# A change to a kernel

A Trainium2 kernel in raw Bass. Each change is traced through the code before it is run; then its result is given, and at the end why.

## The inputs

From the reference program:

~~~python
kernel_name = 'mk_recurrent_d1_jaxref_r8_e1f749'
~~~

The reference program's inputs, by name, type and shape:

~~~text
L0_attn_hidden_states: float32 [4, 256, 512]
L0_attn_in_proj_w: float32 [18560, 512]
L0_attn_conv_w: float32 [10240, 1, 4]
L0_attn_conv_b: float32 [10240]
L0_attn_dt_bias: float32 [128]
L0_attn_D: float32 [128]
L0_attn_norm_w: float32 [8192]
L0_attn_out_proj_w: float32 [512, 8192]
L0_ffn_gate_w: float32 [16, 512]
L0_ffn_u: float32 [896, 512]
L0_ffn_g: float32 [896, 512]
L0_ffn_d: float32 [512, 896]
~~~

## The kernel

This version passes the check below. Parts that the changes do not touch are left out, as marked.

~~~python
from contextlib import ExitStack
import numpy as np
import concourse.bass as bass
from concourse import mybir
ALU = mybir.AluOpType
ACT = mybir.ActivationFunctionType
F32 = mybir.dt.float32
F32R = mybir.dt.float32r
U32 = mybir.dt.uint32
P = 128
T = 1024
H = 512
KT = H // P
NH, HD = 128, 64
G = 8
GH = NH // G
NTT = T // P
# ... lines 18 to 20 left out
NF = NE * FI // P
LO = 32
EPS = 1e-5
# ... lines 24 to 27 left out
NCP = NX * 5 + 2 * NJ
C_DV, C_NW = NX * 5, NX * 5 + NJ
# ... lines 30 to 42 left out
def is_last(g, half):
    return isinstance(g, int) and g == G - 1 and half == 1
def order_of(g, half):
    return LAST if is_last(g, half) else FILL if isinstance(g, int) and g < 0 else HALF
# ... lines 47 to 55 left out
def shifted(g, half, b, d):
    at = order_of(g, half).index(b) + d
# ... lines 58 to 60 left out
        before = (g, 0) if half == 1 else (-1, 1) if isinstance(g, int) and g == 0 else (g - 1, 1)
        return (*before, order_of(*before)[at])
    if at >= len(order_of(g, half)):
        if is_last(g, half):
            return None
        after = following(g, half)
# ... lines 67 to 90 left out
    before = (g, 0) if half == 1 else (-1, 1) if isinstance(g, int) and g == 0 else (g - 1, 1)
# ... lines 92 to 107 left out
def build(nc, hid, wstream, wdt, cparams, dtb, rw, consts, sel, out):
    with ExitStack() as ctx:
# ... lines 110 to 118 left out
        xT_hi = sb("xT_hi", [P, KT, T], F32R)
        xT_lo = sb("xT_lo", [P, KT, T], F32R)
        stg = sb("stg", [P, RING, H])
        w_hi = sb("w_hi", [P, RING, KT, P], F32R)
        w_lo = sb("w_lo", [P, RING, KT, P], F32R)
        wo_hi = sb("wo_hi", [P, NJ, H], F32R)
        wo_lo = sb("wo_lo", [P, NJ, H], F32R)
        yT_hi = sb("yT_hi", [P, NJ, H], F32R)
        yT_lo = sb("yT_lo", [P, NJ, H], F32R)
        acc = sb("acc", [P, NTT, H])
        xc = sb("xc", [P, NJ, H])
        decay = sb("decay", [P, NDEC, 4, 3 * P])
        xdt = sb("xdt", [P, 2, 4, P])
        part = sb("part", [P, 4, H])
        bc = sb("bc", [P, 2, H])
        gm = sb("gm", [P, 2, 2, 3 * P])
        conv = sb("conv", [P, 2, H])
        thx = sb("thx", [P, 2, H])
        thg = sb("thg", [P, 2, H])
        sq = sb("sq", [P, H])
        sqsum = sb("sqsum", [P, H])
        selr = sb("selr", [P, NF, P], F32R)
        rw2 = sb("rw2", [P, KT, 2 * NE], F32R)
        cst = sb("cst", [P, C_A])
        dtg = sb("dtg", [P, 2, 2, 4, GH])
        cpar = sb("cpar", [P, NCP])
        par = sb("par", [P, NCP])
        msq = sb("msq", [P, 4])
        rstd = sb("rstd", [P, 4])
        mhalf = sb("mhalf", [P, 4])
        st6 = sb("st6", [P, NTT, 6])
        mv2 = sb("mv2", [P, NTT, 2])
        ident = cst[:, C_ID:C_ID + P]
        tri3 = cst[:, C_TRI:C_TRI + 3 * P]
        ones = cst[:, C_TRI + P:C_TRI + P + 1]
        pj = [psum(f"pj{i}", [P, H]) for i in range(2)]
        pr = [psum(f"pr{i}", [P, H]) for i in range(4)]
        sc = psum("sc", [P, H])
        tb = psum("tb", [P, H])
# ... lines 158 to 164 stand in the diff
            msp ms rs o acc fin out outs""".split()
        S = {n: sem("s_" + n) for n in names}
        s_load = [sem(f"s_load{i}") for i in range(RING)]
        s_hid = [sem(f"s_hid{i}") for i in range(NTT)]
        s_gout = [sem(f"s_gout{i}") for i in range(4)]
        s_back = [sem(f"s_back{i}") for i in range(NTT)]
        s_dt = [sem(f"s_dt{i}") for i in range(2)]
        s_dec = [sem(f"s_dec{i}") for i in range(NDEC)]
        def f32(ap):
            return ap.bitcast(F32)
        def at(g, half, per, k):
            if isinstance(g, int):
                return max(g * (2 * per) + half * per + k, 0) + 1
            return g * (2 * per) + (half * per + k + 1)
        def oindex(g, k):
            return g * NJ + (NF + k)
        def landed(g, c):
            return g * (16 * GSEQ // RING) + 16 * (c // RING + 1)
        def slot(g, half, b):
            n = index(g, half, b) if isinstance(g, int) else index(0, half, b)
            return n % RING
        def bank(g, half, b):
            n = index(g, half, b) if isinstance(g, int) else index(0, half, b)
            return pj[n % 2]
        def w_dest(i, hi_lo):
            return (w_hi, w_lo)[hi_lo][:, i % RING].rearrange("p k c -> p (k c)")
        def of_half(g, half, m):
            return following(g, half) if m < NEXT else (g, half)
        def pair(g, half, n):
            return (*following(g, half), n - NJ) if n >= NJ else (g, half, n)
        def has_pair(g, half, n):
            return 0 <= n < (NJ if is_last(g, half) else 2 * NJ) and not (isinstance(g, int) and g < 0 and n < NJ)
        block = ctx.enter_context(nc.Block())
        scratch = decay[:, :, :, :].rearrange("p r q c -> p (r q c)")
        dtall, tmp1, tmp2 = scratch[:, 0:1024], scratch[:, 1024:2048], scratch[:, 5120:6144]
        dA = scratch[:, 4096:5120].rearrange("p (t h) -> p t h", t=NTT)
# ... lines 201 to 207 left out
        dt_raw = conv[:, 0:2, :]
# ... lines 209 to 213 left out
        le = rt[:, 0:128].rearrange("p (t e) -> p t e", t=NTT)
        mx8 = rt[:, 128:192].rearrange("p (t e) -> p t e", t=NTT)
        ix8 = rt[:, 192:256].rearrange("p (t e) -> p t e", t=NTT)
        ixf = rt[:, 256:320].rearrange("p (t e) -> p t e", t=NTT)
        den = rt[:, 320:328]
        rden = rt[:, 328:336]
        w2 = rt[:, 336:352].rearrange("p (t e) -> p t e", t=NTT)
        wr = rt[:, 352:480].rearrange("p (t e) -> p t e", t=NTT)
        wr1 = rt[:, 512:640].rearrange("p (t e) -> p t e", t=NTT)
        iota = rt[:, 496:512]
        gate_t = [bc[:, 0, :], bc[:, 1, :], conv[:, 0, :], conv[:, 1, :]] + [part[:, t, :] for t in range(4)]
# ... lines 225 to 227 left out
        def _(sp):
            for i in range(NTT):
                nc.sync.dma_start(acc[:, i, :], hid[i * P:(i + 1) * P, :]).then_inc(s_hid[i], 16)
# ... lines 231 to 235 left out
            nc.sync.dma_start(wdt_raw, wdt).then_inc(S["pw"], 16)
            nc.sync.dma_start(dtb_t, dtb).then_inc(S["tail"], 16)
            nc.sync.dma_start(a_t, consts[:, C_A:C_A + NH]).then_inc(S["tail"], 16)
            nc.sync.dma_start(iota, consts[:, C_IOTA:C_IOTA + NE]).then_inc(S["tail"], 16)
            nc.sync.dma_start(selraw, sel).then_inc(S["tail"], 16)
            nc.sync.dma_start(cpar[:, :], cparams[0]).then_inc(S["cpar"], 16)
            def load_first(s):
                before = FSEQ[s - RING]
                if before[0] == "o":
                    sp.wait_ge(S["ol"], before[2] + 1)
                else:
                    sp.wait_ge(S["wl"], before[1] * 2 * NF + before[2] + 1)
                nc.sync.dma_start(stg[:, s % RING, :], wstream[s]).then_inc(s_load[s % RING], 16)
            stores = [("w", 1, 10), ("w", 1, 12), ("x", 0, 0), ("x", 0, 2)]
            for s in range(RING, SEQ0):
                if FSEQ[s] == ("w", 1, 6):
                    sp.wait_ge(S["cs_c"], 3)
# ... lines 253 to 255 left out
                if FSEQ[s] == ("w", 1, 8):
                    sp.wait_ge(S["dtv"], CS + 2)
                    sp.wait_ge(S["cs_t"], 2)
                    nc.sync.dma_start(dt_scr, drg).then_inc(S["dt_scr"], 16)
                load_first(s)
                if FSEQ[s] in stores:
                    i = stores.index(FSEQ[s])
                    sp.wait_ge(S["fg"], i + 1)
                    nc.sync.dma_start(gate_scr[i * P:(i + 1) * P, :], part[:, i, :]).then_inc(s_gout[i], 16)
            sp.wait_ge(S["scr"], 2 * 16)
            sp.wait_ge(S["dt_scr"], 16)
            def load_piece(g, half, s, i):
                before = piece_before(g, half, s, i, RING)
                if before[0] == "o":
                    sp.wait_ge(S["ol"], oindex(before[1], before[3]) + 1)
                elif before[0] == "b":
                    sp.wait_ge(S["wl"], index(*before[1:]) + 1)
                elif FSEQ[before[1]][0] == "o":
                    sp.wait_ge(S["ol"], FSEQ[before[1]][2] + 1)
                else:
                    sp.wait_ge(S["wl"], FW.index(FSEQ[before[1]]) + 1)
# ... lines 277 to 282 left out
            def load_exponents(g, half, n):
                sp.wait_ge(S["y"], at(g, half, NJ, n - NDEC + 1))
                heads = slice(g * GH + 2 * n, g * GH + 2 * n + 2) if isinstance(g, int) else bass.ds(g * GH + 2 * n, 2)
# ... lines 286 to 288 left out
            def load_dt(g, half):
                sp.wait_ge(S["xdt"], at(g, half, NJ, -NJ))
                gs = slice(g, g + 1) if isinstance(g, int) else bass.ds(g, 1)
                sp.wait_ge(S["exp"], at(g, half, NJ, -NJ))
                src = dt_scr[:, gs, half, :].rearrange("p o x -> p (o x)")
                nc.sync.dma_start(dtg[:, half].rearrange("p k t h -> p (k t h)"), src).then_inc(s_dt[half], 16)
            def load_parameters(g):
                sp.wait_ge(S["cps"], 2 * g)
                nxt = cparams[bass.ds(g, 1)].rearrange("o p c -> (o p) c")
                nc.sync.dma_start(cpar[:, :], nxt).then_inc(S["cpar"], 16)
# ... lines 299 to 308 left out
                    load_dt(g + 1, 0)
                if s == 1 and half == 0:
                    load_dt(g, 1)
            load_dt(0, 0)
            load_dt(0, 1)
            for s in range(4, NJ):
                step(-1, 1, s)
            for s in range(4):
                step(0, 0, s)
            with nc.sync.Fori(0, G - 1) as g:
                for s in range(4, NJ):
                    step(g, 0, s)
                for s in range(NJ):
                    step(g, 1, s)
                for s in range(4):
                    step(g + 1, 0, s)
            for s in range(4, NJ):
                step(G - 1, 0, s)
            for s in range(NJ):
                step(G - 1, 1, s)
            for i in range(4):
                sp.wait_ge(s_gout[i], 16)
            def back(i):
                if i < 4:
                    nc.sync.dma_start(gate_t[i], gate_scr[i * P:(i + 1) * P, :]).then_inc(s_back[i], 16)
                nc.sync.dma_start(hid_t[i], hid[i * P:(i + 1) * P, :]).then_inc(s_back[i], 16)
            sp.wait_ge(S["bcp"], at(G - 1, 1, 1, 1))
            sp.wait_ge(S["silu"], at(G - 1, 1, NX, NX))
            sp.wait_ge(S["wl"], index(G - 1, 1, LAST[-1]) + 1)
            sp.wait_ge(S["ol"], oindex(G - 1, NJ))
            for t in range(4):
                back(t)
            for t in range(4):
                sp.wait_ge(S["y"], at(G - 1, 1, NJ, 5 if t < 3 else 6))
                back(4 + t)
            for n, i in enumerate(FINISH):
# ... lines 345 to 352 stand in the diff
        @block.tensor
        def _(pe):
            for name in "bcp xt y msp o".split():
                nc.tensor.sem_inc(S[name], 1)
            def product(dst, hi_w, lo_w, hi_x, lo_x, first, last):
                nc.tensor.matmul(dst, hi_w, hi_x, start=first, stop=False)
                nc.tensor.matmul(dst, hi_w, lo_x, start=False, stop=False)
                return nc.tensor.matmul(dst, lo_w, hi_x, start=False, stop=last)
            def channels(dst, i, half):
                tok = slice(half * H, (half + 1) * H)
                for k in range(KT):
                    mm = product(dst, w_hi[:, i % RING, k, :], w_lo[:, i % RING, k, :],
                                 xT_hi[:, k, tok], xT_lo[:, k, tok], k == 0, k == KT - 1)
                mm.then_inc(S["pr"], 1)
            def turn_tile(i):
                pe.wait_ge(S["xn"], i + 1)
                if i >= 4:
                    pe.wait_ge(S["xT_lo"], i - 3)
                for k in range(KT):
                    mm = nc.tensor.transpose(tbank[i % 4][:, k * P:(k + 1) * P], acc[:, i, k * P:(k + 1) * P], ident)
                mm.then_inc(S["xn_T"], 1)
            def router():
                pe.wait_ge(S["rwl"], 1)
                pe.wait_ge(S["xT_lo"], NTT)
                for i in range(2):
                    tok = slice(i * H, (i + 1) * H)
                    for k in range(KT):
                        nc.tensor.matmul((ob, pr[2])[i][0:2 * NE, :], rw2[:, k, :], xT_hi[:, k, tok],
                                         start=k == 0, stop=False)
                        mm = nc.tensor.matmul((ob, pr[2])[i][0:NE, :], rw2[:, k, 0:NE], xT_lo[:, k, tok],
                                              start=False, stop=k == KT - 1)
                    mm.then_inc(S["rt_q"], 1)
            def router_turn():
                pe.wait_ge(S["rt_c"], 2)
                for i in range(NTT):
                    mm = nc.tensor.transpose(tb[:, i * 2 * NE:(i + 1) * 2 * NE],
# ... lines 389 to 391 left out
            def steps_in():
                pe.wait_ge(S["wdt_lo"], 1)
                for i in range(2):
                    tok = slice(i * H, (i + 1) * H)
                    for k in range(KT):
                        mm = product((sc, pr[2])[i][:, :], wo_hi[:, 7, k * P:(k + 1) * P], wo_lo[:, 7, k * P:(k + 1) * P],
                                     xT_hi[:, k, tok], xT_lo[:, k, tok], k == 0, k == KT - 1)
                    mm.then_inc(S["pdt"], 1)
            def steps_turn():
                for i in range(2):
                    pe.wait_ge(S["dt_raw"], i + 1)
                    for t in range(4):
                        mm = nc.tensor.transpose((ob, sc)[i][:, t * P:(t + 1) * P], dt_raw[:, i, t * P:(t + 1) * P], ident)
                    mm.then_inc(S["dt_T"], 1)
            def expert_in(half, f, part):
                e, i = half * NF + f, 2 * f + part
                pe.wait_ge(S["wl"], half * 2 * NF + i + 1)
                if part == 0 and half == 0 and f == 0:
                    pe.wait_ge(S["xT_lo"], 4)
# ... lines 411 to 416 left out
            def expert_weights(half, f):
# ... lines 418 to 423 left out
                nc.tensor.matmul(tb[:, :], selr[:, f, :], wT[half], start=True, stop=True).then_inc(S["fw"], 1)
            def experts_out(half, t):
# ... lines 426 to 430 left out
                if i >= 2:
                    pe.wait_ge(S["fg"], i - 1)
# ... lines 433 to 436 left out
            def cumulate():
                pe.wait_ge(S["dtv"], CS)
                for i in range(NTT):
# ... lines 440 to 448 left out
            def cumulate_turn():
                pe.wait_ge(S["cs_c"], 2)
                for i in range(NTT):
# ... lines 452 to 455 left out
            def route():
                pe.wait_ge(S["rt_s"], 1)
                pe.wait_ge(S["dt_raw"], 2)
                for i in range(NTT):
                    mm = nc.tensor.transpose((tb[:, :], pr[2][:, :])[i // 4][0:NE, (i % 4) * P:(i % 4 + 1) * P],
# ... lines 461 to 464 left out
            pe.wait_ge(S["zero"], 1)
            for i in range(3):
                idle(H)
            pe.wait_ge(S["consts"], 16)
# ... lines 469 to 529 left out
            def bc_products(g, half):
                pe.wait_ge(S["silu"], at(g, half, NX, 2))
                before = (g, 0) if half == 1 else (g - 1, 1)
                pe.wait_ge(S["acc"], at(*before, 4, 3))
# ... lines 534 to 540 left out
            def x_turn(g, half, j):
# ... lines 542 to 544 left out
                for t in range(4):
                    mm = nc.tensor.transpose(tb[:, t * P:(t + 1) * P], xc[:, j, t * P:(t + 1) * P], ident)
                mm.then_inc(S["xt"], 1)
            def scan(g, half, j):
# ... lines 549 to 551 left out
                for b in range(2):
                    c0 = 2 * b * P
                    for h in range(2):
                        hd = slice(h * HD, (h + 1) * HD)
                        nc.tensor.matmul(sc[hd, c0:c0 + 2 * P], xdt[:, j % 2, 2 * b, hd],
                                         decay[:, j % NDEC, 2 * h + b, 0:2 * P], start=True, stop=False)
                    for h in range(2):
                        hd = slice(h * HD, (h + 1) * HD)
# ... lines 560 to 562 left out
            def square_sums(g, half):
                pe.wait_ge(S["sa"], at(g, half, NJ - 1, 0))
                pe.wait_ge(S["xdt"], at(g, half, NJ, 0 if isinstance(g, int) and g == G else 2))
                for t in range(4):
                    mm = nc.tensor.matmul(tb[:, t:t + 1], sqsum[:, t * P:(t + 1) * P], ones, start=True, stop=True)
# ... lines 568 to 573 left out
            def out_first(g, half, t):
# ... lines 575 to 578 left out
                pe.wait_ge(S["acc"], at(g, half, 4, t + 1))
                if t == 1 and not is_last(g, half):
# ... lines 581 to 596 left out
            def step(g, half, s, with_out=True):
# ... lines 598 to 605 left out
                if s == 5 and not is_last(g, half):
# ... lines 607 to 646 left out
        def _(act):
            for name in "tap tanh exp tg yhi sq".split():
                nc.scalar.sem_inc(S[name], 1)
            def turned(i):
                act.wait_ge(S["xn_T"], i + 1)
                nc.scalar.activation(xT_hi[:, :, i * P:(i + 1) * P],
                                     tbank[i % 4].rearrange("p (k t) -> p k t", k=KT), ACT.Copy
                                     ).then_inc(S["xT_hi"], 1)
            def split_first(s):
                kind, half, i = FSEQ[s]
                act.wait_ge(s_load[s % RING], 16 * (s // RING + 1))
                if kind == "o":
                    nc.scalar.activation(wo_hi[:, i, :], stg[:, s % RING, :], ACT.Copy).then_inc(S["oh"], 1)
                else:
# ... lines 661 to 663 left out
                    nc.scalar.activation(w_dest(n, 0), stg[:, s % RING, :], ACT.Copy).then_inc(S["wh"], 1)
            def expert_tanh(e):
# ... lines 666 to 668 left out
                nc.scalar.activation(thx[:, e % 2, :], fbank[e % 2][0], ACT.Tanh, scale=0.5).then_inc(S["fth"], 1)
            def expert_hi(e):
# ... lines 671 to 673 left out
                nc.scalar.activation(yT_hi[:, e % NF, :], xc[:, e % 8, :], ACT.Copy).then_inc(S["fhi"], 1)
            def out_tanh(i):
                act.wait_ge(S["fo"], i + 1)
                if i >= 2:
                    act.wait_ge(S["fg"], i - 1)
                nc.scalar.activation(thg[:, i % 2, :], (sc[:, :], ob[:, :])[i % 2], ACT.Tanh, scale=0.5).then_inc(S["fot"], 1)
# ... lines 680 to 683 left out
            nc.scalar.dma_start(cst[:, :], consts[:, 0:C_A]).then_inc(S["consts"], 16)
# ... lines 685 to 689 left out
            nc.scalar.activation(rw2[:, :, 0:NE], rw_raw3, ACT.Copy).then_inc(S["rwh"], 1)
# ... lines 691 to 701 left out
            act.wait_ge(S["pw"], 16)
            nc.scalar.activation(wo_hi[:, 7, :], wdt_raw, ACT.Copy).then_inc(S["wdt_hi"], 1)
            expert_tanh(2)
            split_first(FPOS[FSTEP[2][0]])
            for i in range(2):
                act.wait_ge(S["rt_q"], i + 1)
                nc.scalar.activation(logit_rows[:, i, :], (ob, pr[2])[i][0:2 * NE, :], ACT.Copy).then_inc(S["rt_c"], 1)
# ... lines 709 to 712 left out
            for i in range(2):
                act.wait_ge(S["pdt"], i + 1)
                nc.scalar.activation(dt_raw[:, i, :], (sc, pr[2])[i][:, :], ACT.Copy).then_inc(S["dt_raw"], 1)
# ... lines 716 to 718 left out
            act.wait_ge(S["wz"], 2)
            for i in range(2):
                src = (tb[0:NE, :], pr[2][0:NE, :])[i]
                nc.scalar.activation(wT[i][0:NE, :], src, ACT.Copy).then_inc(S["rt_hi"], 1)
# ... lines 723 to 725 left out
            nc.scalar.activation(tmp2, tmp1, ACT.Exp, scale=-1.0).then_inc(S["sp_e"], 1)
# ... lines 727 to 740 left out
            for i in range(3):
# ... lines 742 to 746 left out
                nc.scalar.activation(dst, src, ACT.Copy).then_inc(S["cs_c"], 1)
# ... lines 748 to 757 left out
            def split(g, half, s, i):
# ... lines 759 to 761 left out
                if p[0] == "o":
# ... lines 763 to 765 left out
                    nc.scalar.activation(wo_hi[:, k, :], stg[:, c % RING, :], ACT.Copy,
                                         scale=par[:, C_NW + k:C_NW + k + 1]).then_inc(S["oh"], 1)
                else:
                    act.wait_ge(S["pr"], index(*p[1:]) - (RING - 1))
                    nc.scalar.activation(w_dest(slot(*p[1:]), 0), stg[:, c % RING, :], ACT.Copy).then_inc(S["wh"], 1)
            def tap(g, half, m):
# ... lines 772 to 776 left out
                nc.scalar.activation(conv[:, m % 2, :], bank(g, half, ("x", m))[:, :], ACT.Identity,
                                     bias=par[:, 5 * m + 4:5 * m + 5], scale=par[:, 5 * m + 3:5 * m + 4]
# ... lines 779 to 783 left out
            def drops(g, half, n, late):
# ... lines 785 to 788 left out
                for h in range(2):
                    for b in range(2):
                        d = decay[:, n % NDEC, 2 * h + b, 2 * P if late else 0:3 * P if late else 2 * P]
                        ins = nc.scalar.activation(d, d, ACT.Relu, scale=-1.0,
# ... lines 793 to 795 left out
            def decays(g, half, n):
                act.wait_ge(S["drop"], g * (2 * NJ) + (half * NJ + n + 1))
                d = decay[:, n % NDEC]
                nc.scalar.activation(d, d, ACT.Exp, scale=-1.0).then_inc(S["exp"], 1)
            def gate_tanh(g, half, j):
                act.wait_ge(S["pr"], index(g, half, ("g", j)) + 1)
                act.wait_ge(S["yg"], at(g, half, NJ, j - 1))
                nc.scalar.activation(thg[:, j % 2, :], bank(g, half, ("g", j))[:, :], ACT.Tanh, scale=0.5
                                     ).then_inc(S["tg"], 1)
            def y_hi(g, half, j):
                act.wait_ge(S["yg"], at(g, half, NJ, j + 1))
                act.wait_ge(S["o"], at(g, half, NJ, -4 if j < 4 else 0))
                nc.scalar.activation(yT_hi[:, j, :], xc[:, j, :], ACT.Copy).then_inc(S["yhi"], 1)
# ... lines 809 to 831 left out
                    before = (g, 0) if half == 1 else (g - 1, 1)
                    y_hi(*before, NJ - 1)
                    square(*before, NJ - 1)
                if has_pair(g, half, s + 2):
                    drops(*pair(g, half, s + 2), 1)
                if mine:
                    tap(g, half, mine[0][1])
                if i < n:
                    split(g, half, s, i)
                    i += 1
                if has_pair(g, half, s + 2):
                    decays(*pair(g, half, s + 2))
                if mine:
                    x_tanh(*of_half(g, half, mine[0][1]), mine[0][1])
                for b in mine[1:]:
                    tap(g, half, b[1])
                while i < n:
                    split(g, half, s, i)
                    i += 1
                for b in mine[1:]:
                    x_tanh(*of_half(g, half, b[1]), b[1])
            for s in range(4, NJ):
                step(-1, 1, s, False)
                out_tanh(s)
            for s in range(5):
                step(0, 0, s, False)
            with nc.scalar.Fori(0, G - 1) as g:
                for s in range(5, NJ):
                    step(g, 0, s)
                for s in range(NJ):
                    step(g, 1, s)
                for s in range(5):
                    step(g + 1, 0, s)
            for s in range(5, NJ):
                step(G - 1, 0, s)
            for s in range(NJ):
# ... lines 868 to 873 stand in the diff
                nc.gpsimd.sem_inc(S[name], 1)
            nc.gpsimd.memset(zeros, 0.0).then_inc(S["zero"], 1)
            nc.gpsimd.memset(mhalf[:, :], -0.5).then_inc(S["xn_p"], 1)
            pool.wait_ge(S["xn_p"], 1)
            def deviation(i):
                pool.wait_ge(S["xn_v"], i + 1)
                nc.gpsimd.tensor_tensor(mv2[:, i, 1:2], mv2[:, i, 1:2], mhalf[:, 0:1], ALU.pow
                                        ).then_inc(S["xn_p"], 1)
            def split_lo(n_value, n, s):
                pool.wait_ge(S["wh"], n_value)
                nc.gpsimd.tensor_tensor(w_dest(n, 1), stg[:, s % RING, :], f32(w_dest(n, 0)), ALU.subtract
                                        ).then_inc(S["wl"], 1)
            for i in range(4):
                deviation(i)
            n = 0
            for s, (kind, half, i) in enumerate(FSEQ):
                if s == RING:
                    for t in range(4, NTT):
                        deviation(t)
                    for i in range(2):
                        nc.gpsimd.memset(f32(wT[i]), 0.0).then_inc(S["wz"], 1)
                if kind == "o":
                    pool.wait_ge(S["oh"], i + 1)
                    nc.gpsimd.tensor_tensor(wo_lo[:, i, :], stg[:, s % RING, :], f32(wo_hi[:, i, :]), ALU.subtract
                                            ).then_inc(S["ol"], 1)
                else:
                    split_lo(n + 1, n, s)
                    n += 1
                if s == 8:
                    pool.wait_ge(S["xn_T"], NTT)
                    nc.gpsimd.memset(acc[:, :, :], 0.0).then_inc(S["init"], 1)
            def split_low(g, half, s, i):
                p = pieces(g, half, s)[i]
                if p[0] == "b":
                    n = index(*p[1:])
                    split_lo(n + 1, slot(*p[1:]), load_number(g, half, s, i)[1])
            def inverse_rms(g, half):
                pool.wait_ge(S["ms"], at(g, half, 1, 1))
                pool.wait_ge(S["acc"], at(g, half, 4, 4))
                nc.gpsimd.tensor_tensor(rstd[:, :], msq[:, :], mhalf[:, :], ALU.pow).then_inc(S["rs"], 1)
            def gated(g, half, j):
                pool.wait_ge(S["u"], at(g, half, NJ, j + 1))
                pool.wait_ge(S["sg"], at(g, half, NJ, j + 1))
                nc.gpsimd.tensor_tensor(xc[:, j, :], xc[:, j, :], thg[:, j % 2, :], ALU.mult).then_inc(S["yg"], 1)
            def add_square(g, half, j):
                pool.wait_ge(S["sq"], at(g, half, NJ, j + 1))
                if j >= 2:
                    pool.wait_ge(S["sa"], at(g, half, NJ - 1, j - 1))
                nc.gpsimd.tensor_tensor(sqsum[:, :], sqsum[:, :], sq[:, :], ALU.add).then_inc(S["sa"], 1)
            def step(g, half, s, with_out=True):
                before = (g, 0) if half == 1 else (g - 1, 1)
                n = len(pieces(g, half, s))
                if n:
                    split_low(g, half, s, 0)
                if with_out and s == 0:
                    add_square(*before, NJ - 1)
                if with_out and s == 2:
                    inverse_rms(*before)
                if s >= 2 and has_pair(g, half, s):
                    add_square(g, half, s - 1)
                for i in range(1, n):
                    split_low(g, half, s, i)
                if has_pair(g, half, s):
                    gated(g, half, s)
            for s in range(4, NJ):
                step(-1, 1, s, False)
            for s in range(4):
                step(0, 0, s, False)
            with nc.gpsimd.Fori(0, G - 1) as g:
                for s in range(4, NJ):
                    step(g, 0, s)
                for s in range(NJ):
                    step(g, 1, s)
                for s in range(4):
                    step(g + 1, 0, s)
            for s in range(4, NJ):
                step(G - 1, 0, s)
            for s in range(NJ):
# ... lines 952 to 957 stand in the diff
                nc.vector.sem_inc(S[name], 1)
            nc.vector.sem_inc(S["acc"], 4)
            def tile_stats(i):
                dve.wait_ge(s_hid[i], 16)
                nc.vector.bn_stats(st6[:, i, :], acc[:, i, :]).then_inc(S["xn_st"], 1)
                dve.wait_ge(S["xn_st"], 2 * i + 1)
                nc.vector.bn_aggr(mv2[:, i, :], st6[:, i, :]).then_inc(S["xn_st"], 1)
                dve.wait_ge(S["xn_st"], 2 * i + 2)
                nc.vector.tensor_scalar(mv2[:, i, 1:2], mv2[:, i, 1:2], EPS, None, ALU.add).then_inc(S["xn_v"], 1)
            def tile_normalize(i):
                dve.wait_ge(S["xn_p"], i + 2)
                nc.vector.tensor_scalar(acc[:, i, :], acc[:, i, :], mv2[:, i, 0:1], mv2[:, i, 1:2],
                                        ALU.subtract, ALU.mult).then_inc(S["xn"], 1)
            def tile_lo(i):
                dve.wait_ge(S["xT_hi"], i + 1)
                sl = slice(i * P, (i + 1) * P)
                nc.vector.tensor_tensor(xT_lo[:, :, sl], tbank[i % 4].rearrange("p (k t) -> p k t", k=KT),
                                        f32(xT_hi[:, :, sl]), ALU.subtract).then_inc(S["xT_lo"], 1)
            def expert_gated(e):
                dve.wait_ge(S["fth"], e + 1)
                nc.vector.scalar_tensor_tensor(out=thx[:, e % 2, :], in0=thx[:, e % 2, :], scalar=1.0,
                                               in1=fbank[e % 2][0], op0=ALU.add, op1=ALU.mult).then_inc(S["fau"], 1)
                dve.wait_ge(S["fau"], 2 * e + 1)
                dve.wait_ge(S["pr"], 2 * e + 2)
                if e == 6:
                    dve.wait_ge(S["rt_p"], 1)
                if e >= 8:
                    dve.wait_ge(S["fhi"], e - 7)
                    dve.wait_ge(S["flo"], e - 7)
                nc.vector.tensor_tensor(xc[:, e % 8, :], thx[:, e % 2, :], fbank[e % 2][1], ALU.mult
                                        ).then_inc(S["fau"], 1)
            def expert_weighted(e):
                dve.wait_ge(S["fw"], e + 1)
                dve.wait_ge(S["fau"], 2 * e + 2)
                nc.vector.scalar_tensor_tensor(out=xc[:, e % 8, :], in0=xc[:, e % 8, :], scalar=0.5,
                                               in1=tb[:, :], op0=ALU.mult, op1=ALU.mult).then_inc(S["fh"], 1)
# ... lines 994 to 997 left out
            def gate_out(i):
# ... lines 999 to 1004 left out
                nc.vector.scalar_tensor_tensor(out=part[:, i % 4, :], in0=thg[:, i % 2, :], scalar=1.0,
                                               in1=(sc[:, :], ob[:, :])[i % 2], op0=ALU.add, op1=ALU.mult
                                               ).then_inc(S["fg"], 1)
            logits = tb[:, 0:NTT * 2 * NE].rearrange("p (t u e) -> p t u e", t=NTT, u=2)
            def router_exponents():
# ... lines 1010 to 1012 left out
                nc.vector.tensor_tensor(le, logits[:, :, 1], le, ALU.add).then_inc(S["rt_x"], 1)
                dve.wait_ge(S["rt_x"], 2)
                for i in range(NTT):
                    nc.vector.max(mx8[:, i, :], le[:, i, :]).then_inc(S["rt_x"], 1)
                dve.wait_ge(S["rt_x"], 10)
                nc.vector.tensor_tensor(le, le, mx8[:, :, 0:1].to_broadcast([P, NTT, NE]), ALU.subtract
                                        ).then_inc(S["rt_d"], 1)
            def router_weights():
                dve.wait_ge(S["rt_e"], 1)
                for i in range(NTT):
                    nc.vector.max(mx8[:, i, :], le[:, i, :]).then_inc(S["rt_x"], 1)
                dve.wait_ge(S["rt_x"], 18)
                for i in range(NTT):
                    nc.vector.max_index(ix8[:, i, :].bitcast(U32), mx8[:, i, :], le[:, i, :]).then_inc(S["rt_x"], 1)
                nc.vector.tensor_tensor(den, mx8[:, :, 0], mx8[:, :, 1], ALU.add).then_inc(S["rt_x"], 1)
# ... lines 1028 to 1031 left out
                nc.vector.tensor_tensor(w2, mx8[:, :, 0:2], rden.unsqueeze(2).to_broadcast([P, NTT, 2]), ALU.mult
                                        ).then_inc(S["rt_x"], 1)
                dve.wait_ge(S["tail"], 16 * 4)
                dve.wait_ge(S["rt_x"], 30)
                for j, dst in enumerate((wr, wr1)):
                    nc.vector.tensor_tensor(dst, iota.unsqueeze(1).to_broadcast([P, NTT, NE]),
                                            ixf[:, :, j:j + 1].to_broadcast([P, NTT, NE]), ALU.is_equal
                                            ).then_inc(S["rt_x"], 1)
                for j, dst in enumerate((wr, wr1)):
                    dve.wait_ge(S["rt_x"], 31 + j)
                    nc.vector.tensor_tensor(dst, dst, w2[:, :, j:j + 1].to_broadcast([P, NTT, NE]), ALU.mult
                                            ).then_inc(S["rt_x"], 1)
                dve.wait_ge(S["rt_x"], 34)
                nc.vector.tensor_tensor(wr, wr, wr1, ALU.add).then_inc(S["rt_s"], 1)
# ... lines 1046 to 1054 left out
            for i in range(5, NTT):
# ... lines 1056 to 1066 left out
            dve.wait_ge(S["wdt_hi"], 1)
            nc.vector.tensor_tensor(wo_lo[:, 7, :], wdt_raw, f32(wo_hi[:, 7, :]), ALU.subtract).then_inc(S["wdt_lo"], 1)
            dve.wait_ge(S["tail"], 16 * 4)
            nc.vector.tensor_copy(selr[:, :, :].rearrange("k f l -> k (f l)"), selraw).then_inc(S["selr"], 1)
            dve.wait_ge(S["cpar"], 16)
            nc.vector.tensor_scalar(par[:, 0:C_DV], cpar[:, 0:C_DV], 0.5, None, ALU.mult).then_inc(S["cps"], 1)
            nc.vector.tensor_copy(par[:, C_DV:NCP], cpar[:, C_DV:NCP]).then_inc(S["cps"], 1)
# ... lines 1074 to 1076 left out
            for i in range(2):
                dve.wait_ge(S["dt_T"], i + 1)
                nc.vector.tensor_tensor(dtall[:, 512 * i:512 * i + 512].rearrange("p (t h) -> p t h", t=4),
                                        (ob[:, :], sc[:, :])[i].rearrange("p (t h) -> p t h", t=4),
                                        dtb_t.unsqueeze(1).to_broadcast([P, 4, NH]), ALU.add).then_inc(S["z"], 1)
            dve.wait_ge(S["rt_hi"], 2)
            for i in range(2):
                nc.vector.tensor_tensor(wT[i][LO:LO + NE, :], (tb[0:NE, :], pr[2][0:NE, :])[i], f32(wT[i][0:NE, :]),
# ... lines 1085 to 1092 left out
            nc.vector.scalar_tensor_tensor(out=tmp2, in0=dtall, scalar=0.0, in1=tmp1, op0=ALU.max, op1=ALU.add
# ... lines 1094 to 1100 left out
            nc.vector.tensor_tensor(dA, tmp1.rearrange("p (t h) -> p t h", t=NTT),
                                    a_t.unsqueeze(1).to_broadcast([P, NTT, NH]), ALU.mult).then_inc(S["dtv"], 1)
# ... lines 1103 to 1138 left out
            def conv_parameters(g):
                dve.wait_ge(S["cpar"], 16 * g + 16)
                dve.wait_ge(S["tap"], at(g, 0, NX, 0))
                dve.wait_ge(S["conv"], at(g, 0, 3 * NX, 0))
                nc.vector.tensor_scalar(par[:, 0:C_DV], cpar[:, 0:C_DV], 0.5, None, ALU.mult).then_inc(S["cps"], 1)
            def channel_parameters(g):
                dve.wait_ge(S["u"], at(g, 0, NJ, 0))
                dve.wait_ge(S["ol"], oindex(g, 0))
                nc.vector.tensor_copy(par[:, C_DV:NCP], cpar[:, C_DV:NCP]).then_inc(S["cps"], 1)
            def taps(g, half, m):
# ... lines 1149 to 1154 left out
                for n in (1, 2, 3):
                    if n > 1:
                        dve.wait_ge(S["conv"], at(xg, xh, 3 * NX, 3 * m + n - 1))
                    nc.vector.scalar_tensor_tensor(out=y[:, :, n:], in0=x[:, :, 0:256 - n],
                                                   scalar=par[:, 5 * m + 3 - n:5 * m + 4 - n], in1=y[:, :, n:],
                                                   op0=ALU.mult, op1=ALU.add).then_inc(S["conv"], 1)
            def x_silu(g, half, m):
# ... lines 1162 to 1170 left out
                nc.vector.scalar_tensor_tensor(out=dst, in0=thx[:, m % 2, :], scalar=1.0, in1=conv[:, m % 2, :],
                                               op0=ALU.add, op1=ALU.mult).then_inc(S["silu"], 1)
            def mask_products(g, half):
                dve.wait_ge(S["bcp"], at(g, half, 1, 1))
                dve.wait_ge(S["w"], at(g, half, NJ, -NJ))
                for b in range(2):
                    nc.vector.tensor_tensor(gm[:, half, b, :], pr[1 + b][:, 0:3 * P], tri3, ALU.mult).then_inc(S["gm"], 1)
            def block_weights(g, half, n):
                dve.wait_ge(S["exp"], at(g, half, NJ, n + 1))
                if n == 0:
                    dve.wait_ge(S["gm"], at(g, half, 2, 2))
                d = decay[:, n % NDEC].rearrange("p (h b) c -> p h b c", h=2)
                nc.vector.tensor_tensor(d, d, gm[:, half].unsqueeze(1).to_broadcast([P, 2, 2, 3 * P]), ALU.mult
                                        ).then_inc(S["w"], 1)
            def x_times_dt(g, half, j):
                dve.wait_ge(S["xt"], at(g, half, NJ, j + 1))
                if j == 0:
                    dve.wait_ge(s_dt[half], 16 * g + 16)
                dve.wait_ge(S["y"], at(g, half, NJ, j - 1))
                dt = dtg[:, half, 0, :, 2 * j:2 * j + 2].unsqueeze(3).to_broadcast([P, 4, 2, HD])
                nc.vector.tensor_tensor(xdt[:, j % 2].rearrange("p t (h d) -> p t h d", h=2),
                                        tb[:, :].rearrange("p (t h d) -> p t h d", t=4, h=2), dt, ALU.mult
                                        ).then_inc(S["xdt"], 1)
            def gate_silu(g, half, j):
                dve.wait_ge(S["tg"], at(g, half, NJ, j + 1))
                nc.vector.scalar_tensor_tensor(out=thg[:, j % 2, :], in0=thg[:, j % 2, :], scalar=1.0,
                                               in1=bank(g, half, ("g", j))[:, :], op0=ALU.add, op1=ALU.mult
                                               ).then_inc(S["sg"], 1)
            def add_scan(g, half, j):
                dve.wait_ge(S["y"], at(g, half, NJ, j + 1))
                if j == 0:
                    dve.wait_ge(S["cps"], 2 * g + 2)
                nc.vector.scalar_tensor_tensor(out=xc[:, j, :], in0=xc[:, j, :], scalar=par[:, C_DV + j:C_DV + j + 1],
                                               in1=sc[:, :], op0=ALU.mult, op1=ALU.add).then_inc(S["u"], 1)
            def y_lo(g, half, j):
                dve.wait_ge(S["yhi"], at(g, half, NJ, j + 1))
                nc.vector.tensor_tensor(yT_lo[:, j, :], xc[:, j, :], f32(yT_hi[:, j, :]), ALU.subtract
                                        ).then_inc(S["ylo"], 1)
            def split_out_lo(g, half, s):
                for i, p in enumerate(pieces(g, half, s)):
                    if p[0] == "o":
                        k, c = p[3], load_number(g, half, s, i)[1]
                        dve.wait_ge(S["oh"], oindex(g, k) + 1)
                        nc.vector.scalar_tensor_tensor(out=wo_lo[:, k, :], in0=stg[:, c % RING, :],
                                                       scalar=par[:, C_NW + k:C_NW + k + 1], in1=f32(wo_hi[:, k, :]),
                                                       op0=ALU.mult, op1=ALU.subtract).then_inc(S["ol"], 1)
            def mean_square(g, half):
                dve.wait_ge(S["msp"], at(g, half, 1, 1))
                dve.wait_ge(S["rs"], at(g, half, 1, 0))
                nc.vector.tensor_scalar(msq[:, :], tb[:, 0:4], 1.0 / (GH * HD), 4.0 * EPS, ALU.mult, ALU.add
                                        ).then_inc(S["ms"], 1)
            def add_output(g, half, t):
                dve.wait_ge(S["o"], at(g, half, NJ, 4 + t + 1))
                dve.wait_ge(S["rs"], at(g, half, 1, 1))
                nc.vector.scalar_tensor_tensor(out=acc[:, 4 * half + t, :], in0=pr[t][:, :], scalar=rstd[:, t:t + 1],
                                               in1=acc[:, 4 * half + t, :], op0=ALU.mult, op1=ALU.add
                                               ).then_inc(S["acc"], 1)
            def step(g, half, s, with_out=True):
                before = (g, 0) if half == 1 else (g - 1, 1)
                mine = [b[1] for b in blocks(g, half, s) if b[0] == "x"]
                if half == 0 and s == 0 and not (isinstance(g, int) and g == 0):
                    channel_parameters(g)
                if half == 1 and s == 4 and not isinstance(g, int):
                    conv_parameters(g + 1)
                if with_out and s == 1 and half == 0:
                    mean_square(*before)
                if has_pair(g, half, s):
                    gate_silu(g, half, s)
                if has_pair(g, half, s + 1):
                    block_weights(*pair(g, half, s + 1))
                if mine:
                    taps(g, half, mine[0])
                if s == 5 and not is_last(g, half):
                    mask_products(*following(g, half))
                if has_pair(g, half, s + 1):
                    x_times_dt(*pair(g, half, s + 1))
                if has_pair(g, half, s):
                    add_scan(g, half, s)
                for m in mine[1:]:
                    taps(g, half, m)
                if s >= 1 and has_pair(g, half, s - 1):
                    y_lo(g, half, s - 1)
                if s == 0 and with_out:
                    y_lo(*before, NJ - 1)
                if mine:
                    x_silu(*of_half(g, half, mine[0]), mine[0])
                if with_out and s == 0 and half == 1:
                    mean_square(*before)
                if not (isinstance(g, int) and g < 0):
                    split_out_lo(g, half, s)
                if with_out and 2 <= s <= 5:
                    add_output(*before, s - 2)
                for m in mine[1:]:
                    x_silu(*of_half(g, half, m), m)
            def finish(n):
                i = FINISH[n]
                dve.wait_ge(s_back[i], 2 * 16 if i < 4 else 16)
                dve.wait_ge(S["acc"], at(G - 1, 0, 4, 4 + 4))
                nc.vector.scalar_tensor_tensor(out=acc[:, i, :], in0=acc[:, i, :], scalar=0.5, in1=gate_t[i],
# ... lines 1270 to 1284 stand in the diff
            for s in range(4):
                step(0, 0, s, False)
            for s in range(4, 7):
                step(0, 0, s, False)
            with nc.vector.Fori(0, G - 1) as g:
                step(g, 0, 7)
                for s in range(NJ):
                    step(g, 1, s)
                for s in range(7):
                    step(g + 1, 0, s)
            step(G - 1, 0, 7)
            for s in range(7):
                step(G - 1, 1, s)
            finish(0)
            finish(1)
            step(G - 1, 1, 7)
            finish(2)
            finish(3)
            y_lo(G - 1, 1, NJ - 1)
            finish(4)
            finish(5)
# ... lines 1306 to 1313 stand in the diff
    a = {k.removeprefix("L0_"): np.asarray(v) for k, v in inputs.items()}
    x = a["attn_hidden_states"].reshape(T, H)
    def contraction_tiles(w):
        return w.T.reshape(KT, P, -1).transpose(1, 0, 2).reshape(P, -1)
    w = a["attn_in_proj_w"]
    inner, gw = NH * HD, GH * HD
    wg, wx = w[:inner].reshape(G, NJ, P, H), w[inner:2 * inner].reshape(G, NJ, P, H)
    wb, wc, wdt = w[2 * inner:2 * inner + G * P], w[2 * inner + G * P:2 * inner + 2 * G * P], w[2 * inner + 2 * G * P:]
    wb, wc = wb.reshape(G, P, H), wc.reshape(G, P, H)
    wo = a["attn_out_proj_w"].T.reshape(G, NJ, P, H)
    fg, fu = a["ffn_g"].reshape(NF, P, H), a["ffn_u"].reshape(NF, P, H)
    fd = a["ffn_d"].T.reshape(NF, P, H)
    def block(g, half, b):
        if b[0] == "g":
            return contraction_tiles(wg[g, b[1]])
        g = g + half if b[1] < NEXT else g
        return contraction_tiles((wb[g], wc[g], *wx[g])[b[1]])
    stream = []
    for kind, _, i in FSEQ:
        if kind == "o":
            stream.append(fd[i])
        else:
            stream.append(contraction_tiles((fg, fu)[i % 2][i // 2]) if kind == "w" else block(-1, 1, ("x", i)))
    for half in [(-1, 1)] + [(g, half) for g in range(G) for half in range(2)]:
        for p in counted(*half):
            stream.append(wo[p[1], p[3]] if p[0] == "o" else block(*p[1:]))
    cw = np.concatenate([a["attn_conv_w"][:, 0, :], a["attn_conv_b"][:, None]], 1)
    cx, cb, cc = cw[:inner].reshape(G, NJ, P, 5), cw[inner:inner + G * P], cw[inner + G * P:]
    cp = np.concatenate([cb.reshape(G, 1, P, 5), cc.reshape(G, 1, P, 5), cx], 1)
    cp = cp.transpose(0, 2, 1, 3).reshape(G, P, NX * 5)
    dv = np.repeat(a["attn_D"], HD).reshape(G, NJ, P).transpose(0, 2, 1)
    nw = a["attn_norm_w"].reshape(G, NJ, P).transpose(0, 2, 1)
    arrays = {
        "hid": x,
        "wstream": np.stack(stream),
        "wdt": contraction_tiles(wdt),
# ... lines 1350 to 1352 left out
        "consts": constants(),
# ... lines 1354 to 1363 left out
~~~

## The check

Each version is built for the chip and then run in the instruction-level simulator with its race detector on. The run must end, and the outputs must be finite and agree with the reference within bounds. A version can fail by a data race, a semaphore race, a deadlock, NaN or inf, wrong values, a read of memory that it has not written, or a refusal by the build. The simulator fills memory that was never written with NaN and refuses most reads of bytes that still belong to an earlier tile. The race detector takes semaphore waits and drains, with what follows from them, as order. Queue order serves between TensorE's matmuls and transposes, except in the row-tile case below; on another engine it does not order a compute instruction's write after an earlier compute instruction's read, whatever the distance. It also counts as data races, when nothing orders them, two engines on one PSUM bank and 32-partition quadrant, reads included; two matmuls from different row tiles of one tiling mode into one bank and quadrant; and two Pool instructions in which different Q7 cores both read or both write the same 16 partitions, the cores being counted from each operand's start partition. A wait on an engine's compute instruction covers its earlier compute instructions. Most reads of SBUF or PSUM bytes last written under another tensor's name are refused, padding included.

## Change 1, to the kernel above

~~~diff
--- before.py
+++ after.py
@@ -158,7 +158,7 @@
         ob = pr[3]
         fbank = [[pj[0][:, :], pj[1][:, :]], [pr[0][:, :], pr[1][:, :]]]
         tbank = [tb[:, :], sc[:, :], ob[:, :], pr[2][:, :]]
-        names = """zero wz consts pw tail cpar xn_st xn_v xn_p xn xn_T xT_hi xT_lo wdt_hi wdt_lo pdt dt_raw dt_T z
+        names = """hg outp zero wz consts pw tail cpar xn_st xn_v xn_p xn xn_T xT_hi xT_lo wdt_hi wdt_lo pdt dt_raw dt_T z
             sp_a sp_e sp_l dtv cs_p cs_c cs_T cs_t scr dt_scr init frl rwh rwl rt_q rt_c rt_p rt_d rt_e rt_x rt_s rt_T
             rt_hi rt_lo selr fp fw fth fau fh fhi flo fo fot fg
             wh wl oh ol pr cps tap conv tanh silu bcp gm drop exp w xt xdt y u tg sg yg yhi sq sa ylo
@@ -345,8 +345,11 @@
                 if i < 4:
                     sp.wait_ge(S["fin"], 2 * n + 2)
                     nc.sync.dma_start(out[i * P:(i + 1) * P, :], acc[:, i, :]).then_inc(S["outs"], 16)
-            for t in range(4):
-                sp.wait_ge(S["out"], 2 * t + 2)
+            for t in (0, 1, 2, 3):
+                if t % 2 == 0:
+                    sp.wait_ge(S["outp"], t // 2 + 1)
+                else:
+                    sp.wait_ge(S["out"], (4, 6)[t // 2])
                 i = 4 + t
                 nc.sync.dma_start(out[i * P:(i + 1) * P, :], acc[:, i, :]).then_inc(S["outs"], 16)
             sp.wait_ge(S["outs"], 16 * NTT)
@@ -868,6 +871,9 @@
                 step(G - 1, 1, s)
             y_hi(G - 1, 1, NJ - 1)
             square(G - 1, 1, NJ - 1)
+            act.wait_ge(S["fg"], NTT)
+            for i in range(4, NTT):
+                nc.scalar.activation(gate_t[i], gate_t[i], ACT.Copy, scale=0.5).then_inc(S["hg"], 1)
         @block.gpsimd
         def _(pool):
             for name in "yg sa rs".split():
@@ -952,6 +958,10 @@
                 step(G - 1, 1, s)
             add_square(G - 1, 1, NJ - 1)
             inverse_rms(G - 1, 1)
+            for t in (0, 2):
+                i = 4 + t
+                pool.wait_ge(S["out"], (1, 0, 3)[t])
+                nc.gpsimd.tensor_tensor(acc[:, i, :], gate_t[i], acc[:, i, :], ALU.add).then_inc(S["outp"], 1)
         @block.vector
         def _(dve):
             for name in "conv silu gm w xdt u sg ylo ms acc".split():
@@ -1270,15 +1280,18 @@
                                                op0=ALU.mult, op1=ALU.mult).then_inc(S["fin"], 1)
                 dve.wait_ge(S["fin"], 2 * n + 1)
                 nc.vector.tensor_tensor(acc[:, i, :], acc[:, i, :], hid_t[i], ALU.add).then_inc(S["fin"], 1)
-            def finish_last(t):
+            def gate_last(t):
                 i = 4 + t
                 dve.wait_ge(S["o"], at(G - 1, 1, NJ, 4 + t + 1))
-                dve.wait_ge(S["rs"], at(G - 1, 1, 1, 1))
+                if t == 0:
+                    dve.wait_ge(S["rs"], at(G - 1, 1, 1, 1))
+                    dve.wait_ge(S["hg"], 4)
                 nc.vector.scalar_tensor_tensor(out=gate_t[i], in0=pr[t][:, :], scalar=rstd[:, t:t + 1], in1=gate_t[i],
                                                op0=ALU.mult, op1=ALU.mult).then_inc(S["out"], 1)
-                dve.wait_ge(S["out"], 2 * t + 1)
-                nc.vector.scalar_tensor_tensor(out=acc[:, i, :], in0=gate_t[i], scalar=0.5, in1=acc[:, i, :],
-                                               op0=ALU.mult, op1=ALU.add).then_inc(S["out"], 1)
+            def add_last(t, done):
+                i = 4 + t
+                dve.wait_ge(S["out"], done)
+                nc.vector.tensor_tensor(acc[:, i, :], gate_t[i], acc[:, i, :], ALU.add).then_inc(S["out"], 1)
             for s in range(4, NJ):
                 step(-1, 1, s, False)
                 gate_out(s)
@@ -1306,8 +1319,12 @@
             mean_square(G - 1, 1)
             finish(6)
             finish(7)
-            for t in range(4):
-                finish_last(t)
+            gate_last(0)
+            gate_last(1)
+            gate_last(2)
+            add_last(1, 2)
+            gate_last(3)
+            add_last(3, 5)
 def kernel(**inputs):
     import concourse.bacc as bacc
     from concourse.bass_utils import run_bass_kernel_spmd
~~~

### Trace

1. The diff, hunk by hunk.
- `names`: two new semaphores, `hg` and `outp`.
- Sync: the last four stores (`acc[:, 4..7, :]`) wait on `outp` 1 and 2 for t = 0, 2, and on `out` 4 and 6 for t = 1, 3.
- Scalar: after `square(G - 1, 1, NJ - 1)`, a wait for `fg` >= 8, then four in-place `ACT.Copy` with scale 0.5 on `gate_t[4..7]`, each adding 1 to `hg`.
- Pool: after `inverse_rms(G - 1, 1)`, additions into `acc[:, 4, :]` and `acc[:, 6, :]`, waiting `out` 1 and 3, incrementing `outp`.
- Vector: `finish_last` becomes `gate_last` (reads `pr[t]`, `rstd`, `gate_t[i]`, writes `gate_t[i]`) and `add_last` (adds into `acc`).
- Vector tail: order gate 0, 1, 2, add 1, gate 3, add 3.

2. Count `out`. Its increments come only from Vector, and it is not in the list pre-incremented by `nc.vector.sem_inc(S[name], 1)`. gate_last(0) makes 1, gate_last(1) 2, gate_last(2) 3, add_last(1, 2) 4, gate_last(3) 5, add_last(3, 5) 6. `add_last(1, 2)` waits for 2, which covers gate 1; `add_last(3, 5)` waits for 5, which covers gate 3. Sync waits 4 for t = 1 and 6 for t = 3, each the increment of the matching addition. The counts agree.

3. Pool. `(1, 0, 3)[t]` gives 1 for t = 0 and 3 for t = 2, the increments of gate_last(0) and gate_last(2). The wait covers Vector's earlier writes of `acc[:, 4, :]` and `acc[:, 6, :]` in `finish`. Both operands are SBUF (`part` and `acc`), so the rule in the Trainium skill's PSUM page that GpSimd cannot touch PSUM is not engaged. The two additions touch different rows of `acc` and of `part`, and each reads and writes its own partitions. Vector's `add_last` uses rows 5 and 7. `outp` 1 and 2 gate the stores of rows 4 and 6. This closes.

4. Could the wait order hang? Pool needs `out` 1, which needs `o`, `rs` and `hg` 4. `rs` comes from `inverse_rms(G - 1, 1)`, which stands before the new Pool wait. `hg` comes from Scalar after `fg` 8, and `fg` reaches 8 with `gate_out(7)` in the `step(-1, 1, s, False)` loop, long before. Nothing in the chain returns to `outp`. No cycle.

5. Reduced waits in `gate_last`: `rs` is waited only at t = 0. Vector runs in order and the wait is a lower bound, so t = 1..3 stand behind it. `o` is still waited for every t before `pr[t]` is read. This closes.

6. What are the bytes Scalar halves? `gate_t = [bc[:, 0, :], bc[:, 1, :], conv[:, 0, :], conv[:, 1, :]] + [part[:, t, :] for t in range(4)]`, so `gate_t[4..7]` is `part[:, 0..3, :]`. The writer is `gate_out(i)`, `out=part[:, i % 4, :]`, i = 4..7, ending with `then_inc(S["fg"], 1)`. `act.wait_ge(S["fg"], NTT)` with NTT = 8 orders Scalar after all of those writes, and also after the Sync stores of the first four gates to the extent that the last `gate_out` already overwrote those slots. The write-side order holds.

7. Who else reads `gate_t[4..7]`? Question: does only `gate_last` read them after the halving? `finish(n)` says no. With `i = FINISH[n]` it computes `out=acc[:, i, :], in0=acc[:, i, :], scalar=0.5, in1=gate_t[i]` with two multiplies, then adds `hid_t[i]`. The `FINISH` line is left out, but the body has `2 * 16 if i < 4 else 16`, Sync posts `back(4 + t)` for all four upper tiles, and `finish(0)` to `finish(7)` are all called; Sync's loop over FINISH stores only `i < 4`, leaving the upper four to the last stores. So four of the eight calls read `part`.

8. Is each of those reads ordered before Scalar's write? Scalar's last waits before the halving are those of `y_hi(G - 1, 1, 7)` and `square(G - 1, 1, 7)`. `y_hi` waits `yg` for j = 7, which Pool's `gated` raises after `u` and `sg` of j = 7. Those are Vector increments inside `step(G - 1, 1, 7)`. Vector's tail order is finish(0), finish(1), step 7, finish(2), finish(3), y_lo, finish(4), finish(5), mean_square, finish(6), finish(7). So the chain covers finish(0) and finish(1) at most.

9. Could something else hold Scalar back until finish(2) to finish(7)? `o` is a TensorE count and `y_hi` waits it at `at(..., 0)`, that is, for outputs of the previous half. The body of `square` is left out, but it feeds `sq`, which Pool's `add_square` waits, which raises `sa`, which `square_sums` waits before `msp`, and `mean_square(G - 1, 1)` waits `msp` ahead of finish(6) and finish(7). Therefore finish(6) and finish(7) come after `square` by necessity, and no wait inside `square` can depend on them without a hang. The only new wait after `square` is `fg`, satisfied since the start. Nothing on Scalar waits `fin`, by the printed lines.

10. And the opposite direction: does Vector wait `hg` before those reads? The only wait is `dve.wait_ge(S["hg"], 4)` in `gate_last(0)`, after finish(7). So for any upper tile among finish(2) to finish(7), Vector's read of `gate_t[i]` and Scalar's write of it have no order in either direction. Of the four upper tiles, at most two fit in finish(0) and finish(1), so at least two are exposed whatever the left-out FINISH order is.

11. The timing is close too. Scalar's halving starts directly after `square`, while Vector is at y_lo, finish(4), finish(5), and then waits for `msp`, which needs Pool and TensorE work after `square`. If the halving lands first, finish multiplies by 0.5 twice, so `acc * 0.25 * gate` also gives wrong numbers. That is a consequence of the same missing order.

12. Smaller items. An immediate scale on an `ACT.Copy` is within what ACTIVATE takes, per the Trainium skill's ScalarE page (`func(scale * in + bias)`). The four copies touch distinct rows. The algebra, halving the gate rather than the product, is right if the reads in `finish` came first.

13. Weighing. The semaphore counts, Pool additions, stores and absence of cycles all hold. The fault met first is the unordered pair: Scalar's write of `part` against Vector's read in `finish` for the upper tiles; it exists on every schedule since no semaphore joins them. Wrong values are possible behind it. The forecast is a data race.

Verdict before the run: it fails with a data race (chance of passing: 4 in 100).

### Result

The version failed with a data race.

~~~text
RaceCondition: Single-core race (core 0)
WRITE(part) without proper synchronization with prior op READ(part) which is DVE instruction #1627, but this WRITE is only synchronized with DVE instructions through #1623.
Prior Instruction I-7864 : DVE TensorScalarPtr wait:S[s_acc]>=65 out=[dt.float32@acc_set+2048:[[4096, 128], [1, 512]]] in=[dt.float32@acc_set+2048:[[4096, 128], [1, 512]], 0.5, dt.float32@part_set:[[2048, 128], [1, 512]]] op0=AluOpType.mult reverse0=False op1=AluOpType.mult reverse1=False apply_transpose=False is_tensor_scalar_addr=False is_scalar_tensor_tensor=True is_tensor_tensor_scan=False negate_second_output=False  update:S[s_fin]++1
Current Instruction I-5713 : ACT Activation wait:S[s_fg]>=8 out=[dt.float32@part_set:[[2048, 128], [1, 512]]] in=[dt.float32@part_set:[[2048, 128], [1, 512]], 0, 0.5, 0] func=ActivationFunctionType.Copy  update:S[s_hg]++1
~~~

## Trying a fix

Step 10 names this pair: ACT's halving, waiting `s_fg`>=8, writes `part` row 0 (`gate_t[4]`); DVE #1627, waiting `s_acc`>=65, reads it in `finish`. ACT is ordered only through #1623. A repair must order ACT after every `finish` product; the last raises `fin` to 15.

~~~diff
--- before.py
+++ after.py
@@ -872,5 +872,5 @@
             y_hi(G - 1, 1, NJ - 1)
             square(G - 1, 1, NJ - 1)
-            act.wait_ge(S["fg"], NTT)
+            act.wait_ge(S["fin"], 2 * NTT - 1)
             for i in range(4, NTT):
                 nc.scalar.activation(gate_t[i], gate_t[i], ACT.Copy, scale=0.5).then_inc(S["hg"], 1)
~~~

Each `finish` adds 2 to `fin`, so 15 is the product of `finish(7)`, behind all reads of `part` in `finish` and all eight `gate_out` writes. The new risk is a deadlock, but `finish(7)` needs nothing that Scalar issues after `square`, and `hg` is awaited only later, in `gate_last(0)`. The later increment to 16 follows 15 on Vector. A hidden second fault in left-out lines remains possible but unlikely. Chance of passing: 93 in 100.

The patched version passed the check.

The run confirms that ordering the halving behind every product in `finish` closes the race without a deadlock; the patched version was not run on a chip. The patch cures the fault and keeps all of the change, but the halving now overlaps at most the second instruction of `finish(7)` on Vector. Only the products of the four upper tiles read `part`, so the try asked too much in saying that a repair must order ACT after every `finish` product. As the order in `FINISH` is left out, the run does not show whether a smaller count would do.

## Why change 1 failed

The check gives the deciding rule: a write needs order after an earlier read on another engine, from a semaphore wait or a drain, or what follows from them. A wait for the producer does not by itself supply it. Before the change Vector alone scaled the product in `finish_last`, and its `fin` waits covered the reads.

The race could give wrong values on a chip too: the Trainium skill's overview says engines run in parallel and synchronize only through semaphores.

The trace in hindsight. The forecast was right. Steps 7, 8 and 10 decided it: `finish` reads `part`, the halving has no wait for all those reads, and `hg` is awaited only later. The message confirms this for tile 4.

Step 8's "finish(0) and finish(1) at most" and step 10's "at least two are exposed whatever the left-out FINISH order is" rested on left-out lines: the body of `square` could wait for `ylo`, raised after `finish(3)`, and then four calls would be covered. The message proves one exposed tile. Step 6's remark on the Sync stores also rested on the left-out start of `gate_out`.

The recounted `out` values 1 to 6 and waits 4 and 6 hold. The patched version keeps the Sync waits and Pool additions of steps 2 and 3 unchanged, and it passes with them.

To carry over. When an in-place write moves to another engine, list every reader of the old value and check that the new writer is ordered after each, by a wait or a drain or what follows from them; a wait for the producer, or by a later consumer, does not by itself order the write after the readers between.
